# A change to a kernel

A Trainium2 kernel in Tile for eight cores. Each change is traced through the code before it is run; then its result is given, and at the end why.

## The inputs

From the reference program:

~~~python
kernel_name = 'mk_macaron_d1_jaxref_r4_499d14'
~~~

The reference program's inputs, by name, type and shape, before any split over the cores:

~~~text
L0_attn_x: bfloat16 [16, 512, 256]
L0_attn_norm_w: bfloat16 [256]
L0_attn_norm_b: bfloat16 [256]
L0_attn_Win: bfloat16 [256, 1024]
L0_attn_conv_w: bfloat16 [512, 1, 4]
L0_attn_conv_b: bfloat16 [512]
L0_attn_dt_w: bfloat16 [512, 512]
L0_attn_dt_b: bfloat16 [512]
L0_attn_A_log: bfloat16 [512, 64]
L0_attn_D: bfloat16 [512]
L0_attn_Bp: bfloat16 [512, 64]
L0_attn_Cp: bfloat16 [512, 64]
L0_attn_Wout: bfloat16 [512, 256]
L0_ffn_kernel: bfloat16 [256, 256]
L0_ffn_bias: bfloat16 [256]
L0_ffn_a: bfloat16 [256, 16]
L0_ffn_b: bfloat16 [16, 256]
~~~

## The kernel

This version passes the check below.

~~~python
from contextlib import ExitStack
from concourse import bass, mybir
from concourse.replica_groups import get_cc_xor_peer_info
BF = mybir.dt.bfloat16
F32 = mybir.dt.float32
I32 = mybir.dt.int32
ALU = mybir.AluOpType
AF = mybir.ActivationFunctionType
ET = mybir.EngineType
AX = mybir.AxisListType
P = 128
NB = 2
T = 512
NT = NB * T
DM = 256
DI = 512
NS = 64
NJ = 8
TB = 32
NBLK = T // TB
NQ = TB // 8
SL = 512 // TB
SB = 16
QS = TB // SB
NU = NS * 8 // (SL * QS)
LEAD = SB + 2
PIECES = (154, 154, 154)
OFFS = (0, 154, 308, 462)
PL = 462
NP = DI - PL
XG = 8
EPS = 1e-5
MAGIC = 12582912.0
SEND = tuple((j,) for j in range(NJ))
HALF = (slice(0, 64), slice(64, 128))
def input_shard_spec():
    return {"L0_attn_x": (("core_a", "core_b", "hbm"), None, None)}
def kernel(tc, ins, outs):
    nc = tc.nc
    V, S, G, PE = nc.vector, nc.scalar, nc.gpsimd, nc.tensor
    x = ins["L0_attn_x"]
    w = {k[len("L0_attn_"):] if k.startswith("L0_attn_") else k[len("L0_"):]: v for k, v in ins.items()}
    out = outs[0]
    with ExitStack() as top:
        cp = top.enter_context(tc.sbuf_pool(name="const", bufs=1))
        ident = cp.tile([P, P], BF, name="ident")
        id64 = cp.tile([P, 64], BF, name="id64")
        perm = cp.tile([P, P], BF, name="perm")
        mask16 = cp.tile([P, SL], BF, name="mask16")
        negh = cp.tile([P, NJ], F32, name="negh")
        V.memset(negh[:], -0.5)
        ones = cp.tile([1, P], BF, name="ones")
        weff = cp.tile([P, 2, DM], BF, name="weff")
        hbias = cp.tile([1, DM], BF, name="hbias")
        wout = cp.tile([P, 4, DM], BF, name="wout")
        x1 = cp.tile([P, NJ, DM], F32, name="x1")
        winz = [cp.tile([P, 2, DI], BF, name=f"winz{i}") for i in range(2)]
        dgD = cp.tile([P, 4, P], BF, name="dgD")
        xnT = [cp.tile([P, 2, 4, P], BF, name=f"xnT{jh}") for jh in range(2)]
        hT = [t[:].rearrange("p k j c -> p k (j c)") for t in xnT]
        hTs = [cp.tile([P, 2, 512], BF, name=f"hTs{jh}") for jh in range(2)]
        szT = cp.tile([P, 4, NT], BF, name="szT")
        xsDT = cp.tile([P, 4, NT], BF, name="xsDT")
        ut1 = cp.tile([P, 4, DI], BF, name="ut1")
        uT1 = cp.tile([P, 4, 512], BF, name="uT1")
        uts = [cp.tile([P, DI], BF, name=f"u{j}")[:] for j in range(4)] + [ut1[:, j, :] for j in range(4)]
        bct = cp.tile([P, NJ, 2 * NS], BF, name="bct")
        cb = cp.tile([P, NJ], F32, name="cb")
        ct = cp.tile([P, T], BF, name="ct")
        dtS = cp.tile([P, 8, T], BF, name="dtS")
        aw = cp.tile([P, 8, NQ, NS], BF, name="aw")
        cw = [cp.tile([P, 32, 64], BF, name=f"cw{h}") for h in range(2)]
        def diag_from(dst, n, base, cm, step):
            G.affine_select(out=dst, in_=dst, compare_op=ALU.not_equal, fill=1.0, base=base,
                            pattern=[[step, n]], channel_multiplier=cm)
        work = ExitStack()
        ep = work.enter_context(tc.sbuf_pool(name="decay", bufs=3))
        ddr = [cp.tile([P, 8, SL, TB], BF, name=f"dd{i}") for i in range(2)]
        bp = work.enter_context(tc.sbuf_pool(name="bwin", bufs=3))
        hbm = top.enter_context(tc.tile_pool(name="hbm", bufs=1, space=bass.MemoryType.DRAM))
        bwd = [hbm.tile([P, 32, 64], BF, name=f"bwd{h}") for h in range(2)]
        xsp = work.enter_context(tc.sbuf_pool(name="xs", bufs=3))
        hpool = cp.tile([P, NP], F32, name="hpool")
        cbp = work.enter_context(tc.sbuf_pool(name="cbd", bufs=2))
        bwin, dds, es, ys, cbds, xss = {}, {}, {}, {}, {}, {}
        def prep_half(hb, eng):
            j, hh = divmod(hb, 2)
            bw = bp.tile([P, 32, 64], BF, name="bw")
            eng.tensor_tensor(bw[:], id64[:, hh * 32:hh * 32 + 32].unsqueeze(2).to_broadcast([P, 32, 64]),
                              bct[:, j, 0:NS].unsqueeze(1).to_broadcast([P, 32, 64]), ALU.mult)
            bwin[hb] = bw
        def load_half(hb):
            j, hh = divmod(hb, 2)
            d = bwd[hh][:]
            for b in range(NB):
                p0 = 64 * b + 32 * hh
                dst = bass.AP(d.tensor, d.offset + p0 * 2048, [[2048 + 64, 32], [1, 64]])
                nc.sync.dma_start(out=dst, in_=bct[p0:p0 + 32, j, 0:NS])
            bw = bp.tile([P, 32, 64], BF, name="bw")
            nc.sync.dma_start(out=bw[:], in_=d)
            bwin[hb] = bw
        def load_dd(k):
            dd = ddr[k % 2]
            for c in range(SL):
                nc.sync.dma_start(out=dd[c::SL, :, c, :], in_=dtS[c::SL, :, k * TB:(k + 1) * TB])
            dds[k] = dd
        def prep_cw(hb, eng):
            hh = hb % 2
            flat = cw[hh][:].rearrange("p a b -> p (a b)")
            dst = bass.AP(flat.tensor, flat.offset + 32 * hh, [list(flat.ap[0]), [65, 32]])
            if eng is S:
                S.activation(dst, ct[:, hb * 32:hb * 32 + 32], AF.Copy)
            else:
                eng.tensor_copy(dst, ct[:, hb * 32:hb * 32 + 32])
        def prep_cb(j, eng):
            c = cbp.tile([P, 64], BF, name="cbd")
            if eng is S:
                S.activation(c[:], id64[:], AF.Copy, scale=cb[:, j:j + 1])
            else:
                eng.tensor_scalar(c[:], id64[:], cb[:, j:j + 1], None, ALU.mult)
            cbds[j] = c
        def prep_dd(k, eng, mask):
            dd = ddr[k % 2]
            for e in range(8):
                eng.tensor_tensor(dd[:, e], mask, dtS[:, e, k * TB:(k + 1) * TB].unsqueeze(1).to_broadcast([P, SL, TB]), ALU.mult)
            dds[k] = dd
        with work:
            ap = work.enter_context(tc.psum_pool(name="a", bufs=2))
            def decay_unit(u, pool=None, touch=None):
                n, i = divmod(u, NU)
                k, o = divmod(n * SB, TB)
                if i == 0:
                    es[n] = ep.tile([P, SB, DI], BF, name="E")
                e, q = divmod(i * QS, NQ)
                a = (ap if pool is None else pool).tile([P, 512], F32, name="a" if pool is None else "pm")
                if touch is not None:
                    kt, c = touch
                    PE.matmul(a[HALF[0], 0:16], lhsT=aw[HALF[1], 0, 0, :], rhs=dds[kt][HALF[1], 0, c, 0:16],
                              start=True, stop=True, skip_group_check=True)
                for qi in range(QS):
                    for s in range(2):
                        PE.matmul(a[HALF[s], qi * SL * SB:(qi + 1) * SL * SB], lhsT=aw[HALF[1 - s], e, q + qi, :],
                                  rhs=dds[k][HALF[1 - s], e, :, o:o + SB], start=True, stop=True, skip_group_check=True)
                d0 = e * 64 + q * SL
                S.activation(es[n][:, :, d0:d0 + SL * QS].rearrange("p t d -> p d t"),
                             a[:].rearrange("p (d t) -> p d t", t=SB), AF.Exp)
            with ExitStack() as pre:
                pp = pre.enter_context(tc.sbuf_pool(name="pre", bufs=1))
                psT = pre.enter_context(tc.psum_pool(name="psT", bufs=2))
                psM = pre.enter_context(tc.psum_pool(name="psM", bufs=4))
                xa = [pp.tile([P, 4, DM], BF, name=f"xa{jh}") for jh in range(2)]
                def load_x(jh):
                    for b in range(NB):
                        nc.sync.dma_start(out=xa[jh][HALF[b]],
                                          in_=x[b, jh * 256:(jh + 1) * 256].rearrange("(j t) m -> t j m", t=64))
                kw = pp.tile([P, 2, DM], BF, name="kw")
                S.dma_start(out=kw[:], in_=w["ffn_kernel"][:, :].rearrange("(k p) f -> p k f", p=P))
                load_x(0)
                la = pp.tile([P, 2, 16], BF, name="la")
                S.dma_start(out=la[:], in_=w["ffn_a"][:, :].rearrange("(k p) f -> p k f", p=P))
                lb = pp.tile([16, DM], BF, name="lb")
                S.dma_start(out=lb[:], in_=w["ffn_b"][:, :])
                bias_raw = pp.tile([1, DM], BF, name="bias_raw")
                S.dma_start(out=bias_raw[:], in_=w["ffn_bias"][:].unsqueeze(0))
                win = pp.tile([P, 2, DI], BF, name="win")
                winr = w["Win"][:, :].rearrange("(k p) f -> p k f", p=P)
                nc.sync.dma_start(out=win[:], in_=winr[:, :, 0:DI])
                load_x(1)
                al = pp.tile([P, 8, NS], BF, name="al")
                for h in range(2):
                    S.dma_start(out=al[HALF[h]], in_=w["A_log"][:, :].rearrange("(k p) f -> p k f", p=64))
                vr = pp.tile([16, P], BF, name="vr")
                for i, nm in enumerate(("conv_b", "dt_b", "D")):
                    nc.sync.dma_start(out=vr[4 * i:4 * i + 4, :], in_=w[nm][:].rearrange("(k p) -> k p", p=P))
                nc.sync.dma_start(out=vr[12:14, :], in_=w["norm_w"][:].rearrange("(k p) -> k p", p=P))
                nc.sync.dma_start(out=vr[14:16, :], in_=w["norm_b"][:].rearrange("(k p) -> k p", p=P))
                cvr = pp.tile([4, P * 4], BF, name="cvr")
                nc.sync.dma_start(out=cvr[:], in_=w["conv_w"][:, 0, :].rearrange("(k p) f -> k (p f)", p=P))
                dtw = pp.tile([P, 4, DI], BF, name="dtw")
                nc.sync.dma_start(out=dtw[:], in_=w["dt_w"][:, :].rearrange("(k p) f -> p k f", p=P))
                bcw = pp.tile([P, 4, 2 * NS], BF, name="bcw")
                nc.sync.dma_start(out=bcw[:, :, 0:NS], in_=w["Bp"][:, :].rearrange("(k p) f -> p k f", p=P))
                nc.sync.dma_start(out=bcw[:, :, NS:2 * NS], in_=w["Cp"][:, :].rearrange("(k p) f -> p k f", p=P))
                for i in range(2):
                    for h in range(2):
                        nc.sync.dma_start(out=winz[i][HALF[h]], in_=winr[HALF[h ^ i], :, DI:2 * DI])
                nc.sync.dma_start(out=wout[:], in_=w["Wout"][:, :].rearrange("(k p) f -> p k f", p=P))
                vv = pp.tile([P, 32], F32, name="vv")
                am = pp.tile([P, 1], F32, name="am")
                amb = pp.tile([P, 1], BF, name="amb")
                g1 = pp.tile([1, 1], F32, name="g1")
                g1b = pp.tile([1, 1], BF, name="g1b")
                laT = pp.tile([16, 2, P], BF, name="laT")
                sc = pp.tile([P, 8], F32, name="sc")
                mx, s0, shi, slo, inv, nh, nl, rr = (sc[:, i:i + 1] for i in range(8))
                qc = pp.tile([P, 2 * DM], F32, name="qc")
                qd = pp.tile([P, 2 * DM], F32, name="qd")
                mq = pp.tile([P, NQ], F32, name="mq")
                mfull = pp.tile([P, SL, TB], BF, name="mfull")
                warm = pp.tile([P, 1], F32, name="warm")
                st = pp.tile([P, NJ, 6], F32, name="st")
                mv = pp.tile([P, NJ, 2], F32, name="mv")
                rs = pp.tile([P, NJ], F32, name="rs")
                xn = [pp.tile([P, 4, DM], BF, name=f"xn{jh}") for jh in range(2)]
                st2 = pp.tile([P, NJ, 6], F32, name="st2")
                mv2 = pp.tile([P, NJ, 2], F32, name="mv2")
                rs2 = pp.tile([P, NJ], F32, name="rs2")
                dg = pp.tile([P, 4, 4, P], BF, name="dg")
                xp = [pp.tile([P, 4, NB, 259], BF, name=f"xp{jh}") for jh in range(2)]
                xsT = xsDT
                dtT = [pp.tile([P, 4, 512], BF, name=f"dtT{jh}") for jh in range(2)]
                af = dtT[1][:].rearrange("p d t -> p (d t)")[:, 0:1024].bitcast(F32).rearrange("p (k s) -> p k s", k=8)
                bcp = qc[:].rearrange("p (j s) -> p j s", j=NJ)
                kwf = kw[:].rearrange("p k f -> p (k f)")
                def tok(jh):
                    return slice(jh * 512, (jh + 1) * 512)
                def split_b(ap):
                    return ap.rearrange("p (j b t) -> p j b t", b=NB, t=64)
                def ln1_stats(jh, jjs):
                    for jj in jjs:
                        j = jh * 4 + jj
                        V.bn_stats(st[:, j, :], xa[jh][:, jj, :])
                        V.bn_aggr(mv[:, j, :], st[:, j, :])
                def ln1_rs(jh):
                    r = slice(jh * 4, jh * 4 + 4)
                    V.tensor_scalar(rs[:, r], mv[:, r, 1], EPS, None, ALU.add)
                    G.tensor_tensor(rs[:, r], rs[:, r], negh[:, r], ALU.pow)
                def ln1_apply(jh):
                    pt = psT.tile([P, 1024], BF, name="pt")
                    for jj in range(4):
                        j = jh * 4 + jj
                        V.tensor_scalar(xn[jh][:, jj, :], xa[jh][:, jj, :], mv[:, j, 0:1], rs[:, j:j + 1], ALU.subtract, ALU.mult)
                        for k in range(2):
                            PE.transpose(pt[:, (k * 4 + jj) * P:(k * 4 + jj + 1) * P], xn[jh][:, jj, k * P:(k + 1) * P], ident[:])
                    S.activation(xnT[jh][:], pt[:].rearrange("p (k j c) -> p k j c", k=2, j=4), AF.Copy)
                def split(hi, lo, src):
                    V.tensor_single_scalar(hi.bitcast(I32), src.bitcast(I32), -4096, ALU.bitwise_and)
                    V.tensor_sub(lo, src, hi)
                def ffn1(jh, jp):
                    pm = psM.tile([P, 512], F32, name="pm")
                    for i in range(2):
                        jj = jp * 2 + i
                        o = pm[:, i * DM:(i + 1) * DM]
                        PE.matmul(o, lhsT=ident[:], rhs=xa[jh][:, jj, :], start=True, stop=False)
                        PE.matmul(o, lhsT=ones[:], rhs=hbias[:], start=False, stop=False)
                        for k in range(2):
                            PE.matmul(o, lhsT=xnT[jh][:, k, jj, :], rhs=weff[:, k, :], start=False, stop=(k == 1))
                    j = jh * 4 + jp * 2
                    S.activation(x1[:, j:j + 2, :], pm[:].rearrange("p (j f) -> p j f", j=2), AF.Copy)
                    return pm
                def ln2_stats(jh, jp, pm):
                    j0 = jh * 4 + jp * 2
                    for j in range(j0, j0 + 2):
                        V.bn_stats(st2[:, j, :], pm[:, (j - j0) * DM:(j - j0 + 1) * DM])
                    for j in range(j0, j0 + 2):
                        V.bn_aggr(mv2[:, j, :], st2[:, j, :])
                    r = slice(j0, j0 + 2)
                    V.tensor_scalar(rs2[:, r], mv2[:, r, 1], 1.0 + EPS, EPS * EPS, ALU.mult, ALU.add)
                    G.tensor_tensor(rs2[:, r], rs2[:, r], negh[:, r], ALU.pow)
                pts = {}
                def ln2_apply(jh):
                    pt = psT.tile([P, 1024], BF, name="pt")
                    for jj in range(4):
                        j = jh * 4 + jj
                        V.tensor_scalar(xn[jh][:, jj, :], x1[:, j, :], mv2[:, j, 0:1], rs2[:, j:j + 1], ALU.subtract, ALU.mult)
                        for k in range(2):
                            PE.transpose(pt[:, (k * 4 + jj) * P:(k * 4 + jj + 1) * P], xn[jh][:, jj, k * P:(k + 1) * P], ident[:])
                    pts[jh] = pt
                def ln2_close(jh):
                    pt = pts[jh]
                    S.activation(hT[jh][:, 0, :], pt[:, 0:512], AF.Identity, scale=vv[:, 12:13], bias=vv[:, 14:15])
                    V.tensor_scalar(hT[jh][:, 1, :], pt[:, 512:1024], vv[:, 13:14], vv[:, 15:16], ALU.mult, ALU.add)
                def inproj(jh):
                    for d in range(4):
                        pm = psM.tile([P, 512], F32, name="pm")
                        for k in range(2):
                            PE.matmul(pm[:], lhsT=win[:, k, d * P:(d + 1) * P], rhs=hT[jh][:, k, :], start=(k == 0), stop=(k == 1))
                        dst = xp[jh][:, d, :, 3:259].rearrange("p b (j t) -> p j b t", t=64)
                        if d % 2 == 0:
                            V.tensor_copy(dst, split_b(pm[:]))
                        else:
                            S.activation(dst, split_b(pm[:]), AF.Copy)
                    if jh == 0:
                        G.tensor_copy(xp[1][:, :, :, 0:3], xp[0][:, :, :, 256:259])
                def conv(jh, ds):
                    for d in ds:
                        pm = psM.tile([P, 512], F32, name="pm")
                        for k in range(4):
                            PE.matmul(pm[:], lhsT=dg[:, d, k, :],
                                      rhs=xp[jh][:, d, :, k:k + 256].rearrange("p b (j t) -> p j b t", t=64),
                                      start=(k == 0), stop=(k == 3))
                        S.activation(xsT[:, d, tok(jh)], pm[:], AF.Silu, bias=vv[:, d:d + 1])
                def dtproj(jh):
                    for d in range(4):
                        pm = psM.tile([P, 512], F32, name="pm")
                        for k in range(4):
                            PE.matmul(pm[:], lhsT=dtw[:, k, d * P:(d + 1) * P], rhs=xsT[:, k, tok(jh)], start=(k == 0), stop=(k == 3))
                        S.activation(dtT[jh][:, d, :], pm[:], AF.Softplus, bias=vv[:, 4 + d:5 + d])
                def dt_by_state(jh, eng):
                    for b in range(NB):
                        for g in range(2):
                            eng.tensor_copy(dtS[HALF[1 - b], g::2, jh * 256:(jh + 1) * 256].rearrange("p d (j t) -> p d j t", t=64),
                                            dtT[jh][HALF[g], :, :].rearrange("p d (j b t) -> p d j b t", b=NB, t=64)[:, :, :, b, :])
                uv = [dtT[0][:].rearrange("p d (h c) -> p d h c", h=2), uT1[:].rearrange("p d (h c) -> p d h c", h=2)]
                def make_u(jh, eng):
                    eng.tensor_tensor(uv[jh], dtT[jh][:].rearrange("p d (h c) -> p d h c", h=2),
                                      xsT[:, :, tok(jh)].rearrange("p d (h c) -> p d h c", h=2), ALU.mult)
                def u_by_token(jh, jj):
                    pt = psT.tile([P, 1024], BF, name="pt")
                    for d in range(4):
                        PE.transpose(pt[:, d * P:(d + 1) * P], uv[jh][:, d, jj // 2, (jj % 2) * P:(jj % 2 + 1) * P], ident[:])
                    V.tensor_copy(uts[jh * 4 + jj], pt[:, 0:DI])
                def make_bc(jh):
                    pm = psM.tile([P, 512], F32, name="pm")
                    for jj in range(4):
                        j = jh * 4 + jj
                        for k in range(4):
                            PE.matmul(pm[:, jj * P:(jj + 1) * P], lhsT=xsT[:, k, j * P:(j + 1) * P], rhs=bcw[:, k, :],
                                      start=(k == 0), stop=(k == 3))
                    V.tensor_copy(bct[:, jh * 4:jh * 4 + 4, :], pm[:].rearrange("p (j f) -> p j f", j=4))
                def make_ct(jh):
                    pm = psM.tile([P, 512], F32, name="pm")
                    for b in range(NB):
                        for k in range(4):
                            PE.matmul(pm[HALF[b], 0:256], lhsT=bcw[:, k, NS:2 * NS], rhs=split_b(xsT[:, k, tok(jh)])[:, :, b, :],
                                      start=(k == 0), stop=(k == 3))
                    V.tensor_copy(ct[:, jh * 256:(jh + 1) * 256], pm[:, 0:256])
                def make_cb(jh):
                    js = slice(jh * 4, jh * 4 + 4)
                    G.tensor_tensor(bcp[:, js], bct[:, js, 0:NS], bct[:, js, NS:2 * NS], ALU.mult)
                    n = NS // 2
                    while n >= 1:
                        o = bcp[:, js, 0:n] if n > 1 else cb[:, js].unsqueeze(2)
                        G.tensor_tensor(o, bcp[:, js, 0:n], bcp[:, js, n:2 * n], ALU.add)
                        n //= 2
                def filler(n):
                    pm = psM.tile([P, 512], F32, name="pm")
                    for _ in range(n):
                        PE.matmul(pm[:], lhsT=ident[:], rhs=win[:, 0, 0:512], start=True, stop=True)
                with tc.manual_schedule(engines={ET.PE, ET.DVE, ET.Activation, ET.Pool}):
                    V.memset(ones[:], 1.0)
                    V.memset(xp[0][:, :, :, 0:3], 0.0)
                    V.memset(warm[:], 0.0)
                    G.memset(ident[:], 0.0)
                    diag_from(ident[:], P, 0, 1, -1)
                    G.memset(id64[:], 0.0)
                    diag_from(id64[:], 64, 0, 1, -1)
                    diag_from(id64[:], 64, -64, 1, -1)
                    V.tensor_reduce(out=am[:], in_=kwf, axis=AX.X, op=ALU.max, apply_absolute_value=True)
                    V.tensor_copy(amb[:], am[:])
                    pt = psT.tile([P, 1024], BF, name="pt")
                    PE.transpose(pt[0:1, 0:P], amb[:], ident[:])
                    ln1_stats(0, (0, 1))
                    V.reduce_max(out=g1[:], in_=pt[0:1, 0:P], axis=AX.X)
                    V.tensor_copy(g1b[:], g1[:])
                    pm = psM.tile([P, 512], F32, name="pm")
                    PE.matmul(pm[:, 0:1], lhsT=ones[:], rhs=g1b[:], start=True, stop=True)
                    ln1_stats(0, (2, 3))
                    ln1_rs(0)
                    pt = psT.tile([P, 1024], BF, name="pt")
                    for k in range(2):
                        PE.transpose(pt[0:16, k * P:(k + 1) * P], la[:, k, :], ident[:])
                    S.activation(laT[:], pt[0:16, 0:2 * P].rearrange("p (k f) -> p k f", k=2), AF.Copy, scale=0.5)
                    pl = psM.tile([P, 512], F32, name="pm")
                    for k in range(2):
                        PE.matmul(pl[:, k * DM:(k + 1) * DM], lhsT=laT[:, k, :], rhs=lb[:], start=True, stop=True)
                    V.tensor_copy(mx, pm[:, 0:1])
                    V.tensor_scalar(s0, mx, 1.0 / 7.0, None, ALU.mult)
                    split(shi, slo, s0)
                    V.scalar_tensor_tensor(rr, shi, -7.0, mx, ALU.mult, ALU.add)
                    V.scalar_tensor_tensor(rr, slo, -7.0, rr, ALU.mult, ALU.add)
                    V.scalar_tensor_tensor(s0, rr, 1.0 / 7.0, s0, ALU.mult, ALU.add)
                    V.reciprocal(inv, s0)
                    V.tensor_scalar(qc[:], kwf, inv, -0.5, ALU.mult, ALU.add)
                    ln1_apply(0)
                    split(shi, slo, s0)
                    V.tensor_scalar(nh, shi, -1.0, None, ALU.mult)
                    V.tensor_scalar(nl, slo, -1.0, None, ALU.mult)
                    V.tensor_scalar(rr, s0, 0.5, None, ALU.mult)
                    V.tensor_scalar(qc[:], qc[:], MAGIC, MAGIC, ALU.add, ALU.subtract)
                    V.tensor_scalar(qc[:], qc[:], 0.5, None, ALU.add)
                    V.scalar_tensor_tensor(qd[:], qc[:], nh, kwf, ALU.mult, ALU.add)
                    V.scalar_tensor_tensor(qd[:], qc[:], nl, qd[:], ALU.mult, ALU.add)
                    V.scalar_tensor_tensor(qd[:], qd[:], inv, qc[:], ALU.mult, ALU.add)
                    V.tensor_scalar(qd[:], qd[:], MAGIC, MAGIC, ALU.add, ALU.subtract)
                    V.tensor_scalar(qd[:], qd[:], -8.0, 7.0, ALU.max, ALU.min)
                    V.scalar_tensor_tensor(weff[:].rearrange("p k f -> p (k f)"), qd[:], rr, pl[:], ALU.mult, ALU.add)
                    pt = psT.tile([P, 1024], BF, name="pt")
                    PE.transpose(pt[:, 0:16], vr[:], ident[0:16, 0:16])
                    for f in range(4):
                        PE.transpose(pt[:, 16 + 4 * f:20 + 4 * f], cvr[:].rearrange("k (p f) -> k p f", f=4)[:, :, f], ident[0:4, 0:4])
                    S.activation(hbias[:], bias_raw[:], AF.Copy, scale=0.5)
                    S.activation(vv[:], pt[:, 0:32], AF.Copy)
                    S.activation(af, al[:], AF.Exp)
                    S.activation(warm[:], warm[:], AF.Silu)
                    def taps(d):
                        for k in range(4):
                            S.activation(dg[:, d, k, :], ident[:], AF.Copy, scale=vv[:, 16 + 4 * k + d:17 + 4 * k + d])
                    taps(0)
                    taps(1)
                    G.memset(ddr[1][:], 0.0)
                    for h in range(2):
                        nc.sync.dma_start(out=bwd[h][:], in_=ddr[1][:].rearrange("p e c t -> p (e c t)")[:, 0:2048].rearrange("p (a b) -> p a b", b=64))
                    G.memset(perm[:], 0.0)
                    diag_from(perm[:], P, -64, 1, -1)
                    diag_from(perm[:], P, 64, 1, -1)
                    filler(9)
                    pma = ffn1(0, 0)
                    pmb = ffn1(0, 1)
                    taps(2)
                    taps(3)
                    for d in range(4):
                        S.activation(dgD[:, d, :], ident[:], AF.Copy, scale=vv[:, 8 + d:9 + d])
                    filler(4)
                    ln1_stats(1, (0, 1, 2, 3))
                    ln2_stats(0, 0, pma)
                    ln2_stats(0, 1, pmb)
                    ln1_rs(1)
                    ln2_apply(0)
                    ln1_apply(1)
                    ln2_close(0)
                    filler(3)
                    inproj(0)
                    pma = ffn1(1, 0)
                    pmb = ffn1(1, 1)
                    ln2_stats(1, 0, pma)
                    ln2_stats(1, 1, pmb)
                    conv(0, (0, 1, 2))
                    ln2_apply(1)
                    ln2_close(1)
                    conv(0, (3,))
                    inproj(1)
                    for h in range(2):
                        G.memset(cw[h][:], 0.0)
                    V.tensor_add(mask16[:], id64[:, 0:16], id64[:, 16:32])
                    for q in range(2, 4):
                        V.tensor_add(mask16[:], mask16[:], id64[:, q * 16:(q + 1) * 16])
                    G.tensor_copy(mfull[:], mask16[:].unsqueeze(2).to_broadcast([P, SL, TB]))
                    V.tensor_reduce(out=mq[:], in_=id64[:].rearrange("p (q r) -> p q r", r=SL), axis=AX.X, op=ALU.add)
                    for q in range(NQ):
                        V.tensor_scalar(aw[:, :, q, :], af, mq[:, q:q + 1], -1.0, ALU.mult, ALU.mult)
                    conv(1, range(4))
                    dtproj(0)
                    dt_by_state(0, V)
                    load_dd(1)
                    prep_dd(0, V, mfull[:])
                    dtproj(1)
                    make_bc(0)
                    make_ct(0)
                    prep_half(0, G)
                    load_half(1)
                    make_u(0, V)
                    make_cb(0)
                    todo = iter(range(LEAD))
                    def units(n):
                        for _ in range(n):
                            i = next(todo)
                            decay_unit(i, psM if i % 3 else None)
                    units(4)
                    u_by_token(0, 0)
                    units(2)
                    make_bc(1)
                    units(1)
                    make_ct(1)
                    make_u(1, V)
                    for d in range(4):
                        nc.sync.dma_start_transpose(ut1[:, :, d * P:(d + 1) * P], uT1[:, d, :])
                    make_cb(1)
                    units(2)
                    u_by_token(0, 1)
                    u_by_token(0, 2)
                    u_by_token(0, 3)
                    dt_by_state(1, V)
                    units(3)
                    pm = psM.tile([P, 512], F32, name="pm")
                    px = pm[:, 0:XG * NP].rearrange("p (t c) -> p t c", t=XG)
                    for t in range(XG):
                        for s in range(2):
                            PE.matmul(px[HALF[s], t, :], lhsT=bwin[0][HALF[s], t, :], rhs=uts[0][HALF[s], PL:DI],
                                      start=True, stop=True, skip_group_check=True)
                    xss[0] = xsp.tile([P, XG, NP], BF, name="xs")
                    S.activation(xss[0][:], px, AF.Copy)
                    prep_cw(0, V)
                    prep_cb(0, V)
                    units(4)
                    for d in range(2):
                        pt = psT.tile([P, 512], F32, name="pt")
                        for k in range(2):
                            PE.matmul(pt[:], lhsT=winz[0][:, k, d * P:(d + 1) * P], rhs=hT[1][:, k, :], start=(k == 0), stop=(k == 1))
                        V.tensor_copy(szT[:, d, 512:1024], pt[:])
                    units(LEAD - 16)
                    for jh in range(2):
                        for h in range(2):
                            nc.sync.dma_start(out=hTs[jh][HALF[h]], in_=hT[jh][HALF[1 - h]])
            evp = top.enter_context(tc.sbuf_pool(name="every", bufs=1, side="right"))
            every = [evp.tile([P, 8, len(js) * DM], BF, name=f"every{i}") for i, js in enumerate(SEND)]
            with ExitStack() as scan:
                gp = scan.enter_context(tc.sbuf_pool(name="g", bufs=12, reuse_waits="tile"))
                hp = scan.enter_context(tc.psum_pool(name="h", bufs=4, reuse_waits="tile"))
                yp = scan.enter_context(tc.psum_pool(name="y", bufs=1, reuse_waits="tile"))
                xpp = scan.enter_context(tc.psum_pool(name="xin", bufs=1, reuse_waits="tile"))
                xps = {}
                def xin(t):
                    gi, r = divmod(t, XG)
                    if r == 0:
                        xps[gi] = xpp.tile([P, XG, NP], F32, name="xin")
                    for s in range(2):
                        PE.matmul(xps[gi][HALF[s], r, :], lhsT=bwin[t // 32][HALF[s], t % 32, :],
                                  rhs=uts[t // 64][HALF[s], PL:DI], start=True, stop=True, skip_group_check=True)
                    if r == XG - 1:
                        xss[gi] = xsp.tile([P, XG, NP], BF, name="xs")
                        S.activation(xss[gi][:], xps[gi][:], AF.Copy)
                def outer(t, p):
                    h = hp.tile([P, 512], F32, name="h")
                    n = PIECES[p]
                    for s in range(2):
                        PE.matmul(h[HALF[s], :n], lhsT=bwin[t // 32][HALF[s], t % 32, :],
                                  rhs=uts[t // 64][HALF[s], OFFS[p]:OFFS[p + 1]],
                                  start=True, stop=(t == 0), skip_group_check=True)
                    return h
                def yjob(j, lhsT, src, half, start=False):
                    c = slice(0, DI) if half is None else slice(half * 256, half * 256 + 256)
                    for s in range(2):
                        PE.matmul(ys[j][HALF[1 - s], c], lhsT=lhsT[HALF[s]], rhs=src[HALF[s], c],
                                  start=start, stop=False, skip_group_check=True)
                def ynext(t, n, lag):
                    while n > 0 and pend and pend[0][0] <= t - lag:
                        ty, half = pend[0]
                        j = ty // 64
                        first = ty % 64 == 0 and j not in ys
                        if first:
                            if n < 2 or (ty and t < ty + 4):
                                return
                            ys[j] = yp.tile([P, DI], F32, name="y")
                        if half is None and n < 2:
                            pend[0:1] = [(ty, 0), (ty, 1)]
                            half = 0
                        n -= 2 if half is None else 1
                        pend.pop(0)
                        if (first and ty == 0) or half in (2, 3):
                            yjob(j, cbds[j], uts[j], None if first else half - 2, first)
                        else:
                            yjob(j, cw[(ty // 32) % 2][:, ty % 32, :], gs[ty], half, first)
                            if first:
                                pend[0:0] = [(ty, 2), (ty, 3)]
                        if ty % 64 == 63 and half != 0:
                            S.activation(uts[j], ys[j][:], AF.Copy)
                zt = [None]
                def zpair(m):
                    i, q = divmod(m, 4)
                    jh, d = divmod(i, 4)
                    k, part = divmod(q, 2)
                    if q == 0:
                        zt[0] = ap.tile([P, 512], F32, name="a")
                    for s in range(2):
                        sw = part ^ s
                        PE.matmul(zt[0][HALF[1 - s]], lhsT=winz[sw][HALF[s], k, d * P + 64 * (1 - s):d * P + 64 * (2 - s)],
                                  rhs=(hTs[jh] if sw else hT[jh])[HALF[s], k, :], start=(q == 0), stop=(q == 3),
                                  skip_group_check=True)
                    if q == 3:
                        S.activation(szT[:, d, jh * 512:(jh + 1) * 512], zt[0][:], AF.Silu)
                with tc.manual_schedule(engines={ET.PE, ET.DVE, ET.Activation, ET.Pool}):
                    G.tensor_copy(hpool[:], xss[0][:, 0, :])
                    hs = [outer(0, p) for p in range(3)]
                    nxt = outer(1, 0)
                    pend, gs = [(0, None)], {}
                    made = LEAD
                    zdone = 0
                    for t in range(1, T):
                        k, r = divmod(t, TB)
                        g = gp.tile([P, DI], BF, name="g")
                        G.tensor_tensor(g[:, PL:DI], hpool[:], es[t // SB][:, t % SB, PL:DI], ALU.mult)
                        if t < T - 1:
                            G.tensor_tensor(hpool[:], g[:, PL:DI], xss[t // XG][:, t % XG, :], ALU.add)
                        for p in range(3):
                            n = PIECES[p]
                            V.tensor_tensor(g[:, OFFS[p]:OFFS[p + 1]], hs[p][:, :n], es[t // SB][:, t % SB, OFFS[p]:OFFS[p + 1]], ALU.mult)
                            if t < T - 1:
                                h = nxt
                                for s in range(2):
                                    PE.matmul(h[HALF[s], :n], lhsT=id64[HALF[s], :], rhs=g[HALF[s], OFFS[p]:OFFS[p + 1]],
                                              start=False, stop=True, skip_group_check=True)
                                hs[p] = h
                                tn, pn = (t, p + 1) if p < 2 else (t + 1, 0)
                                if tn < T - 1:
                                    nxt = outer(tn, pn)
                            if p == 0:
                                ynext(t, 2, 2)
                            if p == 1 and made < NU * T // SB:
                                kd, m = divmod(made, NU * TB // SB)
                                decay_unit(made, touch=(kd + 1, m % SL) if m >= SL + 8 and kd + 1 < NBLK else None)
                                made += 1
                                if made % (NU * TB // SB) == 0:
                                    kd = made // (NU * TB // SB) + 1
                                    if kd < NBLK:
                                        load_dd(kd)
                            elif p == 1 and zdone < 16:
                                zpair(zdone)
                                zdone += 1
                            elif p == 2:
                                ynext(t, 1, 3)
                            if p == 2 and r % XG < XG // 2:
                                t0 = (t // XG + 1) * XG + 2 * (r % XG)
                                if t == 1:
                                    xin(XG)
                                    xin(XG + 1)
                                for tx in (t0, t0 + 1):
                                    if tx < T:
                                        xin(tx)
                        if r == 2 and k + 2 < NBLK:
                            load_half(k + 2)
                        if r == 20 and 2 <= k < 2 + len(SEND):
                            ev = every[k - 2]
                            nc.sync.dma_start(out=ev[:].rearrange("p r f -> p (r f)"),
                                              in_=xsDT[:].rearrange("p d t -> p (d t)")[:, 0:8 * len(SEND[k - 2]) * DM])
                        if r == 10 and k + 1 < NBLK:
                            prep_cw(k + 1, S)
                            if k % 2 == 0 and k + 2 < NBLK:
                                prep_cb((k + 2) // 2, S)
                        pend.append((t, None))
                        gs[t] = g
                    assert zdone == 16
                    while pend:
                        ynext(2 * T, 2, 2)
        tc.no_sync_barrier()
        with ExitStack() as post:
            qp = post.enter_context(tc.sbuf_pool(name="post", bufs=5, reuse_waits="tile"))
            qs = post.enter_context(tc.sbuf_pool(name="posts", bufs=1))
            psA = post.enter_context(tc.psum_pool(name="psA", bufs=2, reuse_waits="tile"))
            psB = post.enter_context(tc.psum_pool(name="psB", bufs=2, reuse_waits="tile"))
            psC = post.enter_context(tc.psum_pool(name="psC", bufs=1, reuse_waits="tile"))
            psF = post.enter_context(tc.psum_pool(name="psF", bufs=1, reuse_waits="tile"))
            psD = post.enter_context(tc.psum_pool(name="psD", bufs=2, reuse_waits="tile"))
            mine = [qs.tile([P, len(js), DM], BF, name=f"mine{i}") for i, js in enumerate(SEND)]
            obs, x2s, mvs, x2Ts = {}, {}, {}, {}
            def keep_warm():
                pw = psF.tile([P, 512], F32, name="pw")
                for d in range(2):
                    PE.matmul(pw[:], lhsT=ident[:], rhs=szT[:, d, 0:512], start=True, stop=True)
            def s_z(d):
                pz = psF.tile([P, 512], F32, name="pw")
                for k in range(2):
                    PE.matmul(pz[:], lhsT=winz[0][:, k, d * P:(d + 1) * P], rhs=hT[1][:, k, :], start=(k == 0), stop=(k == 1))
                S.activation(szT[:, d, 512:1024], pz[:], AF.Silu)
            def s_gate(j):
                ya = psA.tile([P, 4, P], F32, name="ya")
                for d in range(4):
                    PE.matmul(ya[:, d, :], lhsT=uts[j][:, d * P:(d + 1) * P], rhs=perm[:], start=True, stop=False)
                    PE.matmul(ya[:, d, :], lhsT=dgD[:, d, :], rhs=xsDT[:, d, j * P:(j + 1) * P], start=False, stop=True)
                obs[j] = ya
            def s_mul(j):
                yg = qp.tile([P, 4, P], BF, name="yg")
                V.tensor_tensor(yg[:], obs[j][:], szT[:, :, j * P:(j + 1) * P], ALU.mult)
                obs[j] = yg
            def s_proj(j):
                yg = obs[j]
                ob = psB.tile([P, DM], F32, name="ob")
                for d in range(4):
                    PE.matmul(ob[:], lhsT=yg[:, d, :], rhs=wout[:, d, :], start=(d == 0), stop=(d == 3))
                obs[j] = ob
            def s_add(j):
                x2s[j] = qp.tile([P, DM], F32, name="x2")
                V.tensor_add(x2s[j][:], obs[j][:], x1[:, j, :])
            def s_stat(j):
                mvs[j] = (qp.tile([P, 6], F32, name="st3"), qp.tile([P, 2], F32, name="mv3"), qp.tile([P, 1], F32, name="rs3"))
                V.bn_stats(mvs[j][0][:], x2s[j][:])
            def s_aggr(j):
                st3, mv3, rs3 = mvs[j]
                V.bn_aggr(mv3[:], st3[:])
            def s_root(j):
                st3, mv3, rs3 = mvs[j]
                V.tensor_scalar(rs3[:], mv3[:, 1:2], EPS, None, ALU.add)
                G.tensor_tensor(rs3[:], rs3[:], negh[:, 0:1], ALU.pow)
            def s_scale(j):
                st3, mv3, rs3 = mvs[j]
                x2n = qp.tile([P, DM], BF, name="x2n")
                nm3 = qp.tile([P, 1], F32, name="nm3")
                V.scalar_tensor_tensor(nm3[:], mv3[:, 0:1], -1.0, rs3[:], ALU.mult, ALU.mult)
                S.activation(x2n[:], x2s[j][:], AF.Identity, bias=nm3[:], scale=rs3[:])
                mvs[j] = x2n
            def s_turn(j):
                x2n = mvs[j]
                pt = psC.tile([P, 2, P], BF, name="ptc")
                for k in range(2):
                    PE.transpose(pt[:, k, :], x2n[:, k * P:(k + 1) * P], ident[:])
                x2T = qp.tile([P, 2, P], BF, name="x2T")
                S.activation(x2T[:], pt[:], AF.Copy)
                x2Ts[j] = x2T
            def s_ffn(j):
                pf = psD.tile([P, DM], F32, name="pf")
                PE.matmul(pf[:], lhsT=ones[:], rhs=hbias[:], start=True, stop=False)
                for k in range(2):
                    PE.matmul(pf[:], lhsT=x2Ts[j][:, k, :], rhs=weff[:, k, :], start=False, stop=(k == 1))
                obs[j] = pf
            def s_out(j):
                i = next(i for i, js in enumerate(SEND) if j in js)
                V.tensor_add(mine[i][:, j - SEND[i][0], :], obs[j][:], x2s[j][:])
                return i if j == SEND[i][-1] else None
            with tc.collective(replica_groups=[list(range(8))], shared_outs=[e[:] for e in every], sems=len(SEND)) as cc:
                def send(i):
                    root = None
                    for arm in tc.SwitchCoreId([ET.Pool], n=256):
                        me = arm.logical % 8
                        to = get_cc_xor_peer_info(arm.logical, me, node_id_4=arm.node_id_4)
                        cc.remote_dma(every[i][:, me, :], mine[i][:].rearrange("p j f -> p (j f)"), remote_sem=cc.sems[i],
                                      pid=to.peer_pid, routing_id=to.peer_routing_id, dma_engine_mask=to.peer_dma_mask)
                        if me == 0:
                            n = sum(bin(get_cc_xor_peer_info(arm.logical + q, q, node_id_4=arm.node_id_4).peer_dma_mask).count("1")
                                    for q in range(8))
                            cc.wait_inc(cc.sems[i], n, acquire=[every[i][:]])
                def receive(i):
                    for jj, j in enumerate(SEND[i]):
                        for b in range(NB):
                            nc.sync.dma_start(out=out[b::2, j * 64:(j + 1) * 64, :].rearrange("r t m -> t r m"),
                                          in_=every[i][HALF[b], :, jj * DM:(jj + 1) * DM])
                with tc.manual_schedule(engines={ET.PE, ET.DVE, ET.Activation}):
                    s_gate(0)
                    for step in range(NJ + 3):
                        now, old = step < NJ, 0 <= step - 1 < NJ
                        if now:
                            s_mul(step)
                        if step + 1 < NJ:
                            s_gate(step + 1)
                        if step >= 3:
                            s_ffn(step - 3)
                        if now:
                            s_proj(step)
                        if old:
                            s_stat(step - 1)
                        if 0 <= step - 2 < NJ:
                            s_scale(step - 2)
                        if old:
                            s_aggr(step - 1)
                        if step >= 3:
                            i = s_out(step - 3)
                            if i is not None:
                                send(i)
                        if old:
                            s_root(step - 1)
                        if now:
                            s_add(step)
                        if step < 2:
                            c = szT[:, step, 512:1024]
                            S.activation(c, c, AF.Silu)
                            s_z(step + 2)
                        if 0 <= step - 2 < NJ:
                            if step >= NJ:
                                keep_warm()
                            s_turn(step - 2)
                for i in range(len(SEND)):
                    receive(i)
~~~

## The check

Each version is built for the chip and then run in the instruction-level simulator with its race detector on. The run must end, and the outputs must be finite and agree with the reference within bounds. A version can fail by a data race, a semaphore race, a deadlock, NaN or inf, wrong values, a read of memory that it has not written, or a refusal by the build. The simulator fills memory that was never written with NaN and refuses most reads of bytes that still belong to an earlier tile. Tile gives a tile its slot at its first write; tiles of one tag take their slots in the order in which the code first writes them, while other ready work may be reordered; a deadlock over slots is found when the kernel is built. The race detector takes semaphore waits and drains, with what follows from them, as order. Queue order serves between TensorE's matmuls and transposes, except in the row-tile case below; on another engine it does not order a compute instruction's write after an earlier compute instruction's read, whatever the distance. It also counts as data races, when nothing orders them, two engines on one PSUM bank and 32-partition quadrant, reads included; two matmuls from different row tiles of one tiling mode into one bank and quadrant; and two Pool instructions in which different Q7 cores both read or both write the same 16 partitions, the cores being counted from each operand's start partition. A wait on an engine's compute instruction covers its earlier compute instructions. Most reads of SBUF or PSUM bytes last written under another tensor's name are refused, padding included.

## Change 1, to the kernel above

~~~diff
--- before.py
+++ after.py
@@ -82,6 +82,7 @@
         xsp = work.enter_context(tc.sbuf_pool(name="xs", bufs=3))
         hpool = cp.tile([P, NP], F32, name="hpool")
         cbp = work.enter_context(tc.sbuf_pool(name="cbd", bufs=2))
+        obs = {}
         bwin, dds, es, ys, cbds, xss = {}, {}, {}, {}, {}, {}
         def prep_half(hb, eng):
             j, hh = divmod(hb, 2)
@@ -456,22 +457,30 @@
                         for _ in range(n):
                             i = next(todo)
                             decay_unit(i, psM if i % 3 else None)
-                    units(4)
+                    def zproj(d):
+                        pt = psT.tile([P, 512], F32, name="pt")
+                        for k in range(2):
+                            PE.matmul(pt[:], lhsT=winz[0][:, k, d * P:(d + 1) * P], rhs=hT[1][:, k, :], start=(k == 0), stop=(k == 1))
+                        V.tensor_copy(szT[:, d, 512:1024], pt[:])
+                    units(5)
                     u_by_token(0, 0)
+                    units(1)
+                    make_bc(1)
                     units(2)
-                    make_bc(1)
+                    make_ct(1)
                     units(1)
-                    make_ct(1)
+                    u_by_token(0, 1)
+                    units(1)
+                    u_by_token(0, 2)
+                    units(1)
+                    u_by_token(0, 3)
                     make_u(1, V)
                     for d in range(4):
                         nc.sync.dma_start_transpose(ut1[:, :, d * P:(d + 1) * P], uT1[:, d, :])
                     make_cb(1)
-                    units(2)
-                    u_by_token(0, 1)
-                    u_by_token(0, 2)
-                    u_by_token(0, 3)
-                    dt_by_state(1, V)
-                    units(3)
+                    prep_cw(0, V)
+                    prep_cb(0, V)
+                    units(1)
                     pm = psM.tile([P, 512], F32, name="pm")
                     px = pm[:, 0:XG * NP].rearrange("p (t c) -> p t c", t=XG)
                     for t in range(XG):
@@ -480,15 +489,11 @@
                                       start=True, stop=True, skip_group_check=True)
                     xss[0] = xsp.tile([P, XG, NP], BF, name="xs")
                     S.activation(xss[0][:], px, AF.Copy)
-                    prep_cw(0, V)
-                    prep_cb(0, V)
-                    units(4)
-                    for d in range(2):
-                        pt = psT.tile([P, 512], F32, name="pt")
-                        for k in range(2):
-                            PE.matmul(pt[:], lhsT=winz[0][:, k, d * P:(d + 1) * P], rhs=hT[1][:, k, :], start=(k == 0), stop=(k == 1))
-                        V.tensor_copy(szT[:, d, 512:1024], pt[:])
-                    units(LEAD - 16)
+                    zproj(0)
+                    units(2)
+                    zproj(1)
+                    dt_by_state(1, V)
+                    units(LEAD - 14)
                     for jh in range(2):
                         for h in range(2):
                             nc.sync.dma_start(out=hTs[jh][HALF[h]], in_=hT[jh][HALF[1 - h]])
@@ -545,6 +550,11 @@
                                 pend[0:0] = [(ty, 2), (ty, 3)]
                         if ty % 64 == 63 and half != 0:
                             S.activation(uts[j], ys[j][:], AF.Copy)
+                def gate(j, ya):
+                    for d in range(4):
+                        PE.matmul(ya[:, d, :], lhsT=uts[j][:, d * P:(d + 1) * P], rhs=perm[:], start=True, stop=False)
+                        PE.matmul(ya[:, d, :], lhsT=dgD[:, d, :], rhs=xsDT[:, d, j * P:(j + 1) * P], start=False, stop=True)
+                    obs[j] = ya
                 zt = [None]
                 def zpair(m):
                     i, q = divmod(m, 4)
@@ -599,6 +609,8 @@
                                 zdone += 1
                             elif p == 2:
                                 ynext(t, 1, 3)
+                            if t == T - 1 and p < 2:
+                                gate(p, ap.tile([P, 512], F32, name="a")[:].rearrange("p (d c) -> p d c", d=4))
                             if p == 2 and r % XG < XG // 2:
                                 t0 = (t // XG + 1) * XG + 2 * (r % XG)
                                 if t == 1:
@@ -632,7 +644,7 @@
             psF = post.enter_context(tc.psum_pool(name="psF", bufs=1, reuse_waits="tile"))
             psD = post.enter_context(tc.psum_pool(name="psD", bufs=2, reuse_waits="tile"))
             mine = [qs.tile([P, len(js), DM], BF, name=f"mine{i}") for i, js in enumerate(SEND)]
-            obs, x2s, mvs, x2Ts = {}, {}, {}, {}
+            x2s, mvs, x2Ts = {}, {}, {}
             def keep_warm():
                 pw = psF.tile([P, 512], F32, name="pw")
                 for d in range(2):
@@ -643,14 +655,10 @@
                     PE.matmul(pz[:], lhsT=winz[0][:, k, d * P:(d + 1) * P], rhs=hT[1][:, k, :], start=(k == 0), stop=(k == 1))
                 S.activation(szT[:, d, 512:1024], pz[:], AF.Silu)
             def s_gate(j):
-                ya = psA.tile([P, 4, P], F32, name="ya")
-                for d in range(4):
-                    PE.matmul(ya[:, d, :], lhsT=uts[j][:, d * P:(d + 1) * P], rhs=perm[:], start=True, stop=False)
-                    PE.matmul(ya[:, d, :], lhsT=dgD[:, d, :], rhs=xsDT[:, d, j * P:(j + 1) * P], start=False, stop=True)
-                obs[j] = ya
+                gate(j, psA.tile([P, 4, P], F32, name="ya")[:])
             def s_mul(j):
                 yg = qp.tile([P, 4, P], BF, name="yg")
-                V.tensor_tensor(yg[:], obs[j][:], szT[:, :, j * P:(j + 1) * P], ALU.mult)
+                V.tensor_tensor(yg[:], obs[j], szT[:, :, j * P:(j + 1) * P], ALU.mult)
                 obs[j] = yg
             def s_proj(j):
                 yg = obs[j]
@@ -714,13 +722,12 @@
                             nc.sync.dma_start(out=out[b::2, j * 64:(j + 1) * 64, :].rearrange("r t m -> t r m"),
                                           in_=every[i][HALF[b], :, jj * DM:(jj + 1) * DM])
                 with tc.manual_schedule(engines={ET.PE, ET.DVE, ET.Activation}):
-                    s_gate(0)
                     for step in range(NJ + 3):
                         now, old = step < NJ, 0 <= step - 1 < NJ
                         if now:
                             s_mul(step)
-                        if step + 1 < NJ:
-                            s_gate(step + 1)
+                        if step + 2 < NJ:
+                            s_gate(step + 2)
                         if step >= 3:
                             s_ffn(step - 3)
                         if now:
@@ -731,12 +738,12 @@
                             s_scale(step - 2)
                         if old:
                             s_aggr(step - 1)
+                        if old:
+                            s_root(step - 1)
                         if step >= 3:
                             i = s_out(step - 3)
                             if i is not None:
                                 send(i)
-                        if old:
-                            s_root(step - 1)
                         if now:
                             s_add(step)
                         if step < 2:
~~~

### Trace

1. Hunks in order.
 - `obs = {}` moves to kernel scope; no memory.
 - The prologue reorders `units`, `u_by_token`, `make_bc(1)`, `make_ct(1)`, `make_u(1)`, the transposing DMAs, `prep_cw`, `prep_cb` and `dt_by_state(1)`, and wraps the z matmuls as `zproj`. Tags `pt`, `pm`, `a`; buffers `dtS`, `uT1`, `ut1`, `szT`.
 - `gate(j, ya)` is new: matmuls into a given PSUM view.
 - At t = 511, p = 0 and 1, `gate` writes a tile of `ap`, tag `a`.
 - `s_gate` uses `gate`; `s_mul` reads `obs[j]` as a view.
 - The post loop drops `s_gate(0)` and runs `s_gate(step + 2)`.
 - `s_root` moves ahead of `s_out`/`send`.

2. Unit count. TB = 32, SL = 16, SB = 16, QS = 2, so NU = 16 and LEAD = 18. Old sum: 4+2+1+2+3+4+2 = 18. New sum: 5+1+2+1+1+1+1+2+4 = 18. `todo` has exactly 18 entries, so `next` never runs out, and `made = LEAD` still holds. Units 0 to 15 are n = 0, k = 0, o = 0; 16 and 17 are n = 1, k = 0, o = 16. All read `dds[0]`, made by `prep_dd(0, V, mfull[:])` before the region.

3. Does the late `dt_by_state(1, V)` leave a reader without data? It writes `dtS[..., 256:512]` from `dtT[1]`. Before it, `dtS` is read by `load_dd(1)` (columns 32:64) and `prep_dd(0)` (0:32). The first read at 256 or above is `load_dd(8)` in the scan. `dtT[1]` must still hold dt: `make_u(1)` writes `uv[1]`, which is `uT1`, not `dtT[1]`. The alias `af` is last read by the `aw` loop, ahead of `dtproj(1)`. The order is sound.

4. Are the `uts` entries made in time? `u_by_token(0, jj)` reads `uv[0]` = `dtT[0]`, after `make_u(0, V)`. The px block reads `uts[0]`, written by `u_by_token(0, 0)`. The transposing DMAs read `uT1` after `make_u(1, V)` and are all on one SP stream; no other transposing stream appears. `prep_cw(0, V)` reads `ct[:, 0:32]` from `make_ct(0)`; `prep_cb(0, V)` reads `cb[:, 0:1]` from `make_cb(0)`, while `make_cb(1)` writes `cb[:, 4:8]`. Every producer stands earlier in the text.

5. Could slots of `pt`, `pm` or `a` jam in the prologue? Each such tile is filled and drained before the next function starts: PE writes, then V or S reads, in text order. With PE, DVE and Activation in that order, any slot wait points at an earlier text position, so it cannot close a cycle. The `units` choice `psM if i % 3 else None` depends only on i, so tag `a` still gets units 0, 3, 6, 9, 12, 15: six tiles.

6. The new gates. `made` goes from 18 to 512, one per t from t = 1, ending at t = 494: 494 tiles of tag `a`. `zpair` runs for t = 495 to 510, taking a tile at m = 0, 4, 8, 12 (t = 495, 499, 503, 507). So at t = 511 neither is active. The last Silu of zpair stands at t = 510. Gate 0 and gate 1 take the two slots of `a`; both previous owners have their reads earlier in the text.

7. Is the input ready? `gate(0)` reads `uts[0]`, which must already be y. `S.activation(uts[j], ys[j][:], AF.Copy)` for j = 0 is issued when ty = 63 leaves `pend`, for j = 1 at ty = 127. The queue drains up to three half-jobs a step against two added, with lag 2, so by t = 511 both are hundreds of steps old. `perm`, `dgD` and `xsDT` are in `cp`, all written in the prologue.

8. Shapes and flags. `[P, 512]` F32 is one 2 KiB bank, viewed as 4 × 128; `ya[:, d, :]` is 512 bytes. Each d is a start=True, then start=False pair finished before the next start. The Trainium skill's PSUM page says a first matmul clears bits and not data over the bank, so the finished columns survive. `V.tensor_tensor(yg[:], obs[j], ...)` has one PSUM input and one SBUF input, which is legal.

9. Lifetime: `obs[0]` and `obs[1]` live in `ap`, which belongs to `work`; `work` closes before `tc.no_sync_barrier()`, and `s_mul(0)` and `s_mul(1)` read them afterwards. Is the bank rewritten first? `ap` is the first PSUM pool of `work` with 2 banks; `hp`, `yp`, `xpp` take 4+1+1. In post `psA` is the first PSUM pool with 2 banks, so stacked allocation gives it the same two. Tile builds a release per tile that depends on all its accessors, gathered over the whole trace, and `psA` has `reuse_waits="tile"`. By that, the first `psA` write waits for the V read of the old tile. Whether the builder rejects an access to a tile whose pool has closed is not visible in the printed lines.

10. Does that wait close a cycle? PE runs `s_gate(2)` before `s_proj(0)`; V runs `s_mul(0)`, then `s_add(0)`, which needs `s_proj(0)`, and only at step 1 `s_mul(1)`. If `s_gate(2)` landed on gate 1's bank, it would wait for `s_mul(1)`, behind `s_add(0)`, behind `s_proj(0)`, behind `s_gate(2)`: a deadlock. So, if slots alternate, parity decides. Tiles of `a` before the gates: 6 + 494 + 4 = 504, even. With alternating slots gate 0 takes slot 0 and gate 1 slot 1; `psA`'s first tile takes slot 0. `s_gate(2)` then waits on `s_mul(0)`, already ahead of it. A free list served oldest first gives the same: m = 8's slot is freed before m = 12's.

11. Later steps. Step 1: `s_mul(1)` frees slot 1, `s_gate(3)` takes it. Step 2: `s_mul(2)` frees slot 0, `s_gate(4)` takes it. Step 5: `s_gate(7)` follows `s_mul(5)`. Steps 6 and 7 have none. Each write follows its own bank's read in text, so two banks suffice. All of `uts[0..7]` are finished in the scan, and `s_mul` keys exist for every step.

12. PSUM conflicts: `s_mul(0)` reads gate 0's bank while PE may still be in gate 1's bank or the y bank, which are different banks. After the gates PE touches the `a` banks only through `psA`, so the wait of step 9 covers it. Row tiles: the zpair matmuls in these banks are followed by a Silu read before the gate writes, so the full-array gate matmuls are ordered behind them.

13. `s_root` before `s_out`: V computes `rs3` from `mv3` after `s_aggr(step - 1)`, and Pool takes the power. `s_out(step - 3)` shares no bytes with it. `s_scale` reads `rs3` one step later. Pool now traces the pow ahead of the send; the send reads only `mine[i]`. This leaves the semaphore counts of the collective alone.

14. Weighing: values are unchanged, the prologue producers precede readers, and counts agree. The riskiest new access is `s_mul(0)`/`s_mul(1)` reading `ap` tiles after the pool closes, covered by per-tile release over all accessors plus `reuse_waits="tile"` on `psA`, with even parity keeping the banks aligned if slots alternate. The residual risks are a build refusal of a closed pool's tile, a missed wait, or a slot order giving deadlock. The forecast is a pass.

Verdict before the run: it passes the check (chance of passing: 67 in 100).

### Result

The version deadlocked.

~~~text
concourse.bass_interp.DeadlockException: Deadlock detected!
Core 0, ins I-17454, BassTilePoolBoundary (release boundary of pool a) from kernel.py::128 deadlocked waiting for instruction I-17518, InstTensorTensor from kernel.py::661 to complete in instruction I-17454
Core 0, ins I-17454, BassTilePoolBoundary (release boundary of pool a) from kernel.py::128 deadlocked waiting for instruction I-17495, InstTensorTensor from kernel.py::661 to complete in instruction I-17454
Core 0, ins I-17454, BassTilePoolBoundary (release boundary of pool a) from kernel.py::128 deadlocked waiting for instruction I-23025, BassTileRelease from test.py::544 to start in instruction I-17454
Core 0, ins I-17454, BassTilePoolBoundary (release boundary of pool a) from kernel.py::128 deadlocked waiting for instruction I-23026, BassTileRelease from test.py::544 to start in instruction I-17454
Core 0, ins I-17459, InstTileBarrier from kernel.py::637 deadlocked waiting for instruction I-17454, BassTilePoolBoundary (release boundary of pool a) from kernel.py::128 to start in instruction I-17459
Core 0, ins I-17460, BassTilePoolBoundary (alloc boundary of pool post) from kernel.py::639 deadlocked waiting for instruction I-17459, InstTileBarrier from kernel.py::637 to start in instruction I-17460
Core 0, ins I-17463, BassTilePoolBoundary (alloc boundary of pool posts) from kernel.py::640 deadlocked waiting for instruction I-17459, InstTileBarrier from kernel.py::637 to start in instruction I-17463
Core 0, ins I-17466, BassTilePoolBoundary (alloc boundary of pool psA) from kernel.py::641 deadlocked waiting for instruction I-17454, BassTilePoolBoundary (release boundary of pool a) from kernel.py::128 to start in instruction I-17466
Core 0, ins I-17466, 
~~~

## Trying a fix

The printed message, which is cut at I-17466, shows a ring but for its last edge. I-17454, the release boundary of pool `a`, waits for two tensor-tensor instructions of line 661, the `V.tensor_tensor` of `s_mul`. These read the tiles of the two new gates. `ap` is entered in `work`, which closes before `tc.no_sync_barrier()`. The barrier I-17459 waits for I-17454, the boundaries I-17460, I-17463 and I-17466 of the post pools wait for the barrier, and `s_mul` needs its `yg` from pool `post`. The new gate line at `t == T - 1` set this off; step 9 took a release after all accessors as harmless. The repair needs accumulators that outlive `work`. All eight banks are in use in the scan (2+4+1+1), so `ap` itself must live in `top` and replace `psA`, otherwise post would need ten banks.

~~~diff
--- before.py
+++ after.py
@@ -127,5 +127,5 @@
             dds[k] = dd
         with work:
-            ap = work.enter_context(tc.psum_pool(name="a", bufs=2))
+            ap = top.enter_context(tc.psum_pool(name="a", bufs=2))
             def decay_unit(u, pool=None, touch=None):
                 n, i = divmod(u, NU)
@@ -639,5 +639,4 @@
             qp = post.enter_context(tc.sbuf_pool(name="post", bufs=5, reuse_waits="tile"))
             qs = post.enter_context(tc.sbuf_pool(name="posts", bufs=1))
-            psA = post.enter_context(tc.psum_pool(name="psA", bufs=2, reuse_waits="tile"))
             psB = post.enter_context(tc.psum_pool(name="psB", bufs=2, reuse_waits="tile"))
             psC = post.enter_context(tc.psum_pool(name="psC", bufs=1, reuse_waits="tile"))
@@ -656,5 +655,5 @@
                 S.activation(szT[:, d, 512:1024], pz[:], AF.Silu)
             def s_gate(j):
-                gate(j, psA.tile([P, 4, P], F32, name="ya")[:])
+                gate(j, ap.tile([P, 512], F32, name="a")[:].rearrange("p (d c) -> p d c", d=4))
             def s_mul(j):
                 yg = qp.tile([P, 4, P], BF, name="yg")
~~~

Pool `a` now closes after the post section, so the barrier no longer waits for `s_mul`. Post holds 2 banks of `a` plus 2+1+1+2, eight in all. `s_gate(2)` takes the slot that `s_mul(0)` frees, which precedes it in text, and each later gate does likewise. The remaining risks are the pool's closing order, although PSUM itself stays nested, and a race in the moved prologue that the deadlock hid. A pass is likely. Chance of passing: 83 in 100.

The patched version passed the check.

The run confirms that with `ap` in `top` the cycle is gone; the patched version was not run on a chip. The patch cures the fault and keeps both early gates, but the post gates lose `reuse_waits="tile"`. That I-17466 waits for the barrier is not shown: its one whole printed line names I-17454, and the next is cut. "must live in `top`" is too strong: multiplying in the scan into SBUF tiles that outlive `work` is another place.

## Why change 1 failed

A pool's release boundary waits for the readers of its tiles, here the two `s_mul` multiplies, and the barrier after `work` waits for that boundary; the message shows both. The last edge, from `s_mul` back to pool `post`, is read from the code. In the first kernel `s_gate` took its tiles from `psA`, so no tile of `a` was read after `work` closed.

On a chip. The build stops while the instructions are being ordered, so no program exists and nothing reaches a chip.

The trace in hindsight. Step 9 went wrong. It saw that `s_mul(0)` and `s_mul(1)` read `ap` tiles after `work` closes, then assumed that a release per tile, with `reuse_waits="tile"` on `psA`, reduced this to a wait on one bank. It left open only a refusal to access a closed pool's tile. The message shows a boundary for the whole pool.

Step 10 looked for a cycle but only through slot parity. Its count 6 + 494 + 4 = 504 is right, yet it treats the wrong wait. The hand-over of slot 1 in step 11 and the cover for the `a` banks in step 12 rest on step 9's wait and fall with it. In the patched version all gates share one pool, and the hand-over is an ordinary reuse of its slots. Step 14 repeated step 9's cover and named deadlock only through slot order. Step 5's premise is also too wide: earlier in the prologue `pma`, `pmb` and `pts[0]` stay open across other functions. That has no part in this failure.

The printed code had the pieces. Asking what the end of `work` must wait for, and where that reader's own output is allocated, leads to the loop.

To carry over. When a change carries a pool's tile into code after the pool has closed, list the tile's last readers and check that none needs a pool or barrier that itself waits for that close.
